# A change to a kernel

A Trainium2 kernel in raw Bass. Each change is traced through the code before it is run; then its result is given, and at the end why.

## The inputs

From the reference program:

~~~python
kernel_name = 'mk_conv_attn_hybrid_d2_conv_nchw512_r4_4478a4'
~~~

The reference program's inputs, by name, type and shape:

~~~text
x: float32 [2, 128, 16, 16]
L0_conv_log_A: float32 [16]
L0_conv_dt_w: float32 [16]
L0_conv_dt_b: float32 []
L0_conv_ln_w: float32 [16, 16]
L0_conv_ln_b: float32 [16, 16]
L1_attn_w_qkv: float32 [384, 128]
L1_attn_w_out: float32 [128, 128]
L1_attn_b_out: float32 [128]
~~~

## The kernel

This version passes the check below. Parts that the changes do not touch are left out, as marked.

~~~python
import math
from contextlib import ExitStack
import concourse.bass as bass
from concourse import mybir
F32 = mybir.dt.float32
F16 = mybir.dt.float16
BF16 = mybir.dt.bfloat16
U32 = mybir.dt.uint32
I32 = mybir.dt.int32
ALU = mybir.AluOpType
ACT = mybir.ActivationFunctionType
AX_X = mybir.AxisListType.X
P = 128
B, C, HW = 2, 128, 256
D = 16
HALVES = HW // P
NT = B * HALVES
ROWS = P // D
GROUP = C // 32
HEADS, HD = 8, 16
HG = 4
NG = B * HEADS // HG
VW = 32
EPS = 1e-5
FIELD = 1 << 16
DECAY = -math.log(0.9)
LO, OUT_LO, SHL, SHR = 16, 32, 39, 40
WIN = 4
LN_EXP_SET = 6
WARM_X, WARM_Z, WARM_SCAN, WARM_PV, WARM_OUT = 9, 1, 5, 5, 7
SHIFT_UNIT = 256.0
SHIFT_PAIR = 1.4451980835487744e+17
SP_CAP = 30.0
def conv_attn_ffn(nc, x, log_A, dt_w, dt_b, ln_w, ln_b, w_qkv, w_out, b_out, out):
    with ExitStack() as ctx:
        def sb(name, shape, dt=F32):
            return ctx.enter_context(nc.sbuf_tensor(name, shape, dt))
        def sem(name):
            return ctx.enter_context(nc.semaphore(name))
        x_sb = sb("x_sb", [P, B, HW])
        wqkv_sb = sb("wqkv_sb", [P, 3, P])
        wout_sb = sb("wout_sb", [P, P])
        wout_pad = sb("wout_pad", [P, 2, HG, VW])
        params = sb("params", [5, P])
        loga_bc = sb("loga_bc", [P, D])
        dtb_bc = sb("dtb_bc", [P, 1])
        bout_bc = sb("bout_bc", [P, P])
        wT = sb("wT", [P, 3, P])
        woutT = sb("woutT", [P, 2, P])
        pcol = sb("pcol", [P, 5])
        dtw_blocks = sb("dtw_blocks", [P, ROWS])
# ... lines 52 to 57 left out
        ident = sb("ident", [P, P])
        ident16 = sb("ident16", [P, P], F16)
        group_avg = sb("group_avg", [P, P])
        row_mask = sb("row_mask", [P, ROWS])
        qmk = sb("qmk", [P, HW], F16)
        index_less_16 = sb("index_less_16", [P, D])
        iota_i = sb("iota_i", [P, D])
# ... lines 65 to 98 left out
        qT, kT = stacks[:, 0, :, :], stacks[:, 1, :, :]
# ... lines 100 to 102 left out
        probs = sb("probs", [P, B * HEADS, HALVES, HW])
        pvq = sb("pvq", [P, NG, HW // VW, VW])
        rsum = sb("rsum", [P, NG, HW // VW])
        on = sb("on", [P, NG, HW // VW, VW])
# ... lines 107 to 117 left out
        neg_fm = sb("neg_fm", [P, NT])
        above = sb("above", [P, NT, SHR + 1])
        t3 = sb("t3", [P, NT, C])
        lift = sb("lift", [P, NT])
        turn = sb("turn", [P, NT])
        active = sb("active", [P, NT])
# ... lines 124 to 130 left out
        field = sb("field", [P, NT, 2], U32)
        mask_at = sb("mask_at", [P, 2])
        hot_at = sb("hot_at", [P, 2, D])
        hot = sb("hot", [P, NT, 2, D])
        ident2 = sb("ident2", [P, P], F16)
        eq2 = sb("eq2", [P, NT, 2, VW + WIN], F16)
        warm = sb("warm", [P, 512], BF16)
        y_sb = sb("y_sb", [P, B, HW])
        ps = ctx.enter_context(nc.psum_tensor("ps", [P, 8, 512], F32))
        xhT_ps, aT_ps, y0T_ps = ps[:, 0:2, 0:HW], ps[:, 2:6:2, 0:HW], ps[:, 3:6:2, 0:HW]
        w_ps = ps[:, 6, :]
        g_ps = ps[:, 7, 0:6].rearrange("p (b k) -> p b k", k=3)
        pcol_ps = ps[:, 5, 0:5]
        xcT_ps = ps[:, 2:6:2, 0:HW]
        z_ps = [ps[:, 3, HW + D * b:HW + D * (b + 1)] for b in range(B)]
        kb_ps = ps[:, 5, HW:HW + D]
        xtT_ps = ps[:, 0:6:5, 0:HW]
        qkv_ps = ps[:, 2:6, :]
        stacks_ps = [ps[:, bank, :].bitcast(F16).rearrange("p (o a t) -> p o a t", o=2, a=2) for bank in (6, 7, 6, 6)]
        s1_ps = [ps[:, 0, :], ps[:, 1, :]]
        s2_ps = [ps[:, 2:4, :], ps[:, 4:6, :]]
        woutT_ps = ps[:, 7, 0:2 * P]
        mT_ps = ps[:, 7, 0:HW // 2].bitcast(F16)
        pv_ps = [ps[:, bank, 0:HW] for bank in (6, 6, 6, 7)]
        proj_ps = [ps[:, 0, 0:HW].rearrange("p (t c) -> p t c", c=C), ps[:, 0:2, HW:HW + C]]
        y_ps = [ps[:, 4, 0:HW].rearrange("p (t c) -> p t c", c=C), ps[:, 4:6, HW:HW + C]]
        s_x = sem("x_in")
        s_wqkv, s_wout, s_params, s_bc, s_bout = sem("wqkv_in"), sem("wout_in"), sem("params_in"), sem("bc_in"), sem("bout_in")
        s_ident, s_gavg, s_consts, s_pad = sem("ident"), sem("gavg"), sem("consts"), sem("pads")
        s_pool = sem("pool_step")
        s_dve = sem("dve_step")
        s_act = sem("act_step")
        s_gst, s_gps, s_rsin, s_rs = sem("gstats"), sem("gavg_done"), sem("rs_in"), sem("rs_ready")
        s_y0c, s_negmu, s_xcv, s_xca, s_y0 = sem("y0_coefs"), sem("negmu"), sem("xc_dve"), sem("xc_act"), sem("y0_ready")
        s_xcTp, s_xcT, s_diag, s_kb = sem("xcT_done"), [sem(f"xcT{b}_ready") for b in range(B)], sem("diag_ready"), sem("kb_done")
        s_ones, s_zr = sem("ones_ready"), sem("z_ready")
        s_xhT, s_y0T, s_pcolT, s_wTp = sem("xhT_done"), sem("y0T_done"), sem("pcolT_done"), sem("wT_done")
        s_pcol, s_dtw, s_wT, s_ela = sem("pcol_ready"), sem("dtw_ready"), sem("wT_ready"), sem("expA_ready")
        s_xnv, s_xna, s_z = sem("xn_dve"), sem("xn_act"), sem("z_done")
        s_kz = sem("key_zeros")
        s_wmean, s_wc = sem("weight_means"), sem("centred_weights")
        s_warm = sem("warm_ready")
        s_scan, s_tst = sem("scan_done"), sem("tstats_ready")
# ... lines 174 to 182 left out
        s_s1, s_max, s_mp, s_mT = sem("s1_done"), sem("max_ready"), sem("mparts_ready"), sem("mT_done")
        s_mre, s_mro = sem("even_shifts"), sem("odd_shifts")
        s_s2, s_exp, s_pv, s_oT = sem("s2_done"), sem("exp_done"), sem("pv_done"), sem("oT_ready")
        s_pvq, s_rsum, s_on = sem("pvq_ready"), sem("rsum_ready"), sem("on_ready")
        s_wpad, s_wo, s_woT = sem("wout_padded"), sem("woutT_done"), sem("woutT_ready")
        s_proj, s_t2 = sem("proj_done"), sem("t2_ready")
        s_nfm, s_eqz = sem("t3_coefs"), sem("one_hots_zeroed")
        s_above, s_hot = sem("channels_tested"), sem("hot_fields_ready")
        s_fst = sem("last_fstats")
        s_t1b, s_fmv, s_frs = sem("t1b_ready"), sem("fvar_ready"), sem("frs_ready")
# ... lines 193 to 195 left out
        def twice(v):
            return v.rearrange("p (h d) -> p h d", d=HD).unsqueeze(2).broadcast_to([P, HEADS, 2, HD])
        def tiles(b):
            return range(HALVES * b, HALVES * (b + 1))
        def group_stacks(g, e):
            b, pair = g // 2, 2 * (g % 2)
            return stacks[:].rearrange("p o (a e) t -> p o a e t", e=2)[:, :, pair:pair + 2, e, HW * b:HW * (b + 1)]
        @block.sync
        def _(sp):
            xv = x.rearrange("b c h w -> c b (h w)")
            sp.dma_start(x_sb[:], xv).then_inc(s_x, 16)
            sp.dma_start(wqkv_sb[:], w_qkv.rearrange("(k p) h -> p k h", p=P)).then_inc(s_wqkv, 16)
            sp.dma_start(wout_sb[:], w_out).then_inc(s_wout, 16)
            yv = out.rearrange("b c h w -> c b (h w)")
            for b in range(B):
                sp.wait_ge(s_y[b], (1, HALVES)[b])
                sp.dma_start(yv[:, b, :], y_sb[:, b, :]).then_inc(s_out, 16)
            sp.wait_ge(s_out, 16 * B)
        @block.gpsimd
        def _(pool):
            given = {}
            def link(*many, s=s_pool):
                for ins in many:
                    given[s] = given.get(s, 0) + 1
                    ins.then_inc(s, 1)
                pool.wait_ge(s, given[s])
# ... lines 222 to 248 left out
            pool.wait_ge(s_diag, B)
            qv, kv = (m.rearrange("p (g a e) t -> p g a e t", a=2, e=2) for m in (qT, kT))
            for e in range(2):
                free = slice(P // 2 * (1 - e), P // 2 * (2 - e))
                pool.wait_ge(s_kz, e + 1)
                if e == 0:
                    pool.wait_ge(s_xnv, HALVES)
                    pool.wait_ge(s_wmean, 1)
                    pool.tensor_tensor(wc[:], wqkv_sb[:], wmean[:].unsqueeze(2).broadcast_to([P, 3, P]), ALU.subtract)\
                        .then_inc(s_wc, 1)
                    pool.wait_ge(s_wc, 1)
                for a in range(2):
                    row = P // 2 * (1 - e) + VW * a
                    link(pool.memset(kv[row:row + 2, :, a, e, :].bitcast(F32), SHIFT_PAIR), s=s_pad)
                link(pool.memset(qT.rearrange("p (a e) t -> p a e t", e=2)[free, :, e, :].bitcast(F32), 0.0), s=s_pad)
            def second_lows(t):
                pool.wait_ge(s_lo, t + 1)
                low = parts[:, t, :, :, 3, :]
                slot = parts[:, t, 0, :, 2, :]
                both = bass.AP(slot.tensor, slot.offset, [slot.ap[0], [HEADS * 4 * HD - HD, 2], [4 * HD, HEADS], [1, HD]])
                pool.tensor_copy(both, low).then_inc(s_dup, 1)
            second_lows(0)
            second_lows(1)
            pool.wait_ge(s_trs, 2)
            for t in tiles(1):
                pool.tensor_scalar(xt[:, t, :], t1[:, t, :], tmv[:, t, 0:1], trs[:, t:t + 1],
                                   ALU.subtract, ALU.mult).then_inc(s_xt, 1)
            pool.wait_ge(s_dup, 2)
            pool.wait_ge(s_xt, 2)
            link(pool.memset(wout_pad[:], 0.0))
            pool.wait_ge(s_wout, 16)
            pool.tensor_copy(wout_pad[:].rearrange("p g j w -> p (g j) w")[:, :, 0:HD],
                             wout_sb[:].rearrange("p (h d) -> p h d", d=HD)).then_inc(s_wpad, 1)
            link(pool.memset(mparts[:].bitcast(F32), 0.0), s=s_pad)
            pool.wait_ge(s_wpad, 1)
            link(pool.iota(qmk[:], pattern=[[1, HW]], base=0, channel_multiplier=-1,
                           allow_small_or_imprecise_dtypes=True))
            link(pool.tensor_scalar(qmk[:], qmk[:], 0.0, 0.0, ALU.max, ALU.add), s=s_consts)
            link(pool.iota(iota_i[:], pattern=[[1, D]], base=0, channel_multiplier=0,
                      allow_small_or_imprecise_dtypes=True), s=s_consts)
            link(pool.iota(index_less_16[:], pattern=[[1, D]], base=-D, channel_multiplier=0,
                      allow_small_or_imprecise_dtypes=True), s=s_consts)
            for k in range(2):
                link(pool.tensor_scalar(hot_at[:, k, :], iota_i[:], float(FIELD << 4 * k), 2.0, ALU.mult, ALU.add),
                     s=s_consts)
                link(pool.memset(mask_at[:, k:k + 1], float((FIELD << 4 * k) * (D - 1) + 2)), s=s_consts)
            link(pool.memset(flip[:].bitcast(F32), 0.0), s=s_consts)
            link(pool.tensor_scalar(ident2[:], ident16[:], 2.0, 0.0, ALU.mult, ALU.add), s=s_consts)
            pool.memset(eq2[:], 0.0).then_inc(s_eqz, 1)
            second_lows(2)
            second_lows(3)
            pool.wait_ge(s_bout, 16)
            for b in range(B):
                pool.wait_ge(s_t1, b + 1)
                for t in tiles(b):
                    pool.tensor_tensor(t1b[:, t, :], t1[:, t, :], bout_bc[:], ALU.add).then_inc(s_t1b, 1)
            for g in range(NG - 1):
                pool.wait_ge(s_rsum, g + 1)
                pool.tensor_tensor(on[:, g, :, :], pvq[:, g, :, :],
                                   rsum[:, g, :].unsqueeze(2).broadcast_to([P, HW // VW, VW]), ALU.mult)\
                    .then_inc(s_on, 1)
            for b in range(B):
                ts = slice(HALVES * b, HALVES * (b + 1))
                if b == 1:
                    pool.wait_ge(s_rsum, NG)
                    pool.tensor_tensor(on[:, NG - 1, :, :], pvq[:, NG - 1, :, :],
                                       rsum[:, NG - 1, :].unsqueeze(2).broadcast_to([P, HW // VW, VW]), ALU.mult)\
                        .then_inc(s_on, 1)
                pool.wait_ge(s_frs, b + 1)
                link(pool.tensor_scalar(neg_frs[:, ts], frs[:, ts], -1.0, 0.0, ALU.mult, ALU.add),
                     pool.tensor_scalar(one_frs[:, ts], frs[:, ts], 1.0, 0.0, ALU.add, ALU.add))
                pool.tensor_tensor(neg_fm[:, ts], fmv[:, ts, 0], neg_frs[:, ts], ALU.mult).then_inc(s_nfm, 1)
                pool.wait_ge(s_above, b + 1)
                link(pool.tensor_scalar(lift[:, ts], above[:, ts, SHL], 0.5, 0.5, ALU.mult, ALU.add))
                pool.tensor_tensor(hot[:, ts, :, :], hot_at[:].unsqueeze(1).broadcast_to([P, HALVES, 2, D]),
                                   lift[:, ts].unsqueeze(2).unsqueeze(3).broadcast_to([P, HALVES, 2, D]), ALU.mult)\
                    .then_inc(s_hot, 1)
        @block.scalar
        def _(act):
            act.add_instruction(mybir.InstLoadActFuncSet(name=nc.get_next_instruction_name(),
                                                         act_func_set_id=LN_EXP_SET, ins=[], outs=[]))
            lw = ln_w.rearrange("(t a) d -> t (a d)", t=HALVES)
            lb = ln_b.rearrange("(t a) d -> t (a d)", t=HALVES)
            act.dma_start(params[0:2, :], lw).then_inc(s_params, 16)
            act.dma_start(params[2:4, :], lb).then_inc(s_params, 16)
            act.dma_start(params[4:5, :].rearrange("p (r d) -> p r d", d=D),
                          dt_w.rearrange("(a r d) -> a r d", a=1, r=1).broadcast_to([1, ROWS, D]))\
               .then_inc(s_params, 16)
            act.dma_start(loga_bc[:], log_A.rearrange("(a d) -> a d", a=1).broadcast_to([P, D])).then_inc(s_bc, 16)
            act.dma_start(dtb_bc[:], dt_b.broadcast_to([P, 1])).then_inc(s_bc, 16)
            act.dma_start(bout_bc[:], b_out.rearrange("(a d) -> a d", a=1).broadcast_to([P, P])).then_inc(s_bout, 16)
            steps = [0]
            def link(ins):
                steps[0] += 1
                ins.then_inc(s_act, 1)
                act.wait_ge(s_act, steps[0])
            act.wait_ge(s_pcolT, 1)
            act.copy(pcol[:], pcol_ps).then_inc(s_pcol, 1)
# ... lines 347 to 351 left out
            link(act.activation(rs_ln[:], rs_in[:], ACT.Ln))
            act.activation(rs[:], rs_ln[:], ACT.Exp, scale=-0.5).then_inc(s_rs, 1)
            act.wait_ge(s_bc, 32)
            act.activation(exp_loga[:], loga_bc[:], ACT.Exp).then_inc(s_ela, 1)
            def y0_part(b):
                act.wait_ge(s_y0c, 2)
                act.activation(y0[:, b, :], x_sb[:, b, :], ACT.Identity, bias=neg_ms[:, b:b + 1],
                               scale=one_s[:, b:b + 1]).then_inc(s_y0, 1)
            y0_part(0)
            act.wait_ge(s_min, 1)
            link(act.activation(sp_exp[:], sp_min[:], ACT.Exp))
            act.activation(sp_ln[:], sp_exp[:], ACT.Ln, bias=1.0).then_inc(s_spl, 1)
            act.wait_ge(s_spa, 1)
            for b in range(B):
                act.activation(decay[:, b, :, :], sp_a[:, b, :].unsqueeze(2).broadcast_to([P, D, D]),
                               ACT.Exp, scale=-1.0).then_inc(s_dec, 1)
            y0_part(1)
            act.wait_ge(s_pcol, 1)
            act.wait_ge(s_xhT, 2)
            for h in range(HALVES):
                act.activation(xn[:, HALVES + h, :], xhT_ps[:, 1, P * h:P * (h + 1)], ACT.Identity,
                               bias=pcol[:, 2 + h:3 + h], scale=pcol[:, h:h + 1]).then_inc(s_xna, 1)
            act.wait_ge(s_wTp, 1)
            act.mul(wT[:, 0, :], w_ps[:, 0:P], 1.0 / (math.sqrt(HD) * DECAY)).then_inc(s_wT, 1)
            act.copy(wT[:, 1:3, :], w_ps[:, P:3 * P].rearrange("p (k h) -> p k h", k=2)).then_inc(s_wT, 1)
            def by_channel(b):
                act.wait_ge(s_xtTp, b + 1)
                act.copy(xtT[:, HW * b:HW * (b + 1)], xtT_ps[:, b, :]).then_inc(s_xtT, 1)
            def high_parts(t):
                act.wait_ge(s_qkv, t + 1)
                if t < HALVES:
                    act.activation(parts[:, t, :, :, 0, :].rearrange("p o h d -> p (o h) d"),
                                   qkv_ps[:, t, 0:2 * P].rearrange("p (g d) -> p g d", d=HD), ACT.Identity,
                                   scale=trs[:, t:t + 1]).then_inc(s_hi0, 1)
                    return
                act.copy(parts[:, t, 0, :, 0:2, :], twice(qkv_ps[:, t, 0:P])).then_inc(s_hi, 1)
                act.copy(parts[:, t, 1, :, 0:4:2, :], twice(qkv_ps[:, t, P:2 * P])).then_inc(s_hi, 1)
            def second_highs(t):
                act.wait_ge(s_hi0, t + 1)
                slot = parts[:, t, 0, :, 1, :]
                both = bass.AP(slot.tensor, slot.offset, [slot.ap[0], [HEADS * 4 * HD + HD, 2], [4 * HD, HEADS], [1, HD]])
                act.copy(both, parts[:, t, :, :, 0, :]).then_inc(s_hi1, 1)
            by_channel(0)
            for b in range(B):
                act.wait_ge(s_tmv, 2 * b + 2)
                link(act.activation(tln[:, 2 * b:2 * b + 2], tmv[:, 2 * b:2 * b + 2, 1], ACT.Ln, bias=EPS))
                act.activation(trs[:, 2 * b:2 * b + 2], tln[:, 2 * b:2 * b + 2], ACT.Exp, scale=-0.5)\
                   .then_inc(s_trs, 1)
                if b == 0:
# ... lines 401 to 405 left out
            def v_part(t):
                act.wait_ge(s_lo, t + 1)
                if t == 0:
                    act.wait_ge(s_pad, 1)
                values = qkv_ps[:, t, 2 * P:3 * P].rearrange("p (h d) -> p h d", d=HD)
                if t < HALVES:
                    act.activation(v_aug[:, t, :, 0:HD], values, ACT.Identity, scale=trs[:, t:t + 1]).then_inc(s_v, 1)
                else:
                    act.copy(v_aug[:, t, :, 0:HD], values).then_inc(s_v, 1)
            def even_stacks(g):
                act.wait_ge(s_stacks, g + 1)
                if g == 0:
                    for a in range(2):
                        act.copy(group_stacks(g, 0)[0:P // 2, :, a, :], stacks_ps[g][0:P // 2, :, a, :])\
                           .then_inc(s_even0, 1)
                    return
                act.copy(group_stacks(g, 0)[0:P // 2], stacks_ps[g][0:P // 2]).then_inc(s_even, 1)
            def even_shifts(g):
                act.wait_ge(s_mT, g + 1)
                act.copy(qT.rearrange("p (a e) t -> p a e t", e=2)[P // 2:P, 2 * (g % 2):2 * (g % 2) + 2, 0,
                                                                      HW * (g // 2):HW * (g // 2 + 1)],
                         mT_ps[P // 2:P, :].unsqueeze(1).broadcast_to([P // 2, 2, HW])).then_inc(s_mre, 1)
            def token_scale(b):
                act.wait_ge(s_fmv, 2 * b + 2)
                link(act.activation(fln[:, 2 * b:2 * b + 2], fmv[:, 2 * b:2 * b + 2, 1], ACT.Ln, bias=EPS))
                act.activation(frs[:, 2 * b:2 * b + 2], fln[:, 2 * b:2 * b + 2], ACT.Exp, scale=-0.5)\
                   .then_inc(s_frs, 1)
            def plus_normalised(b):
                act.wait_ge(s_nfm, b + 1)
                for t in tiles(b):
                    act.activation(t3[:, t, :], t2[:, t, :], ACT.Identity, bias=neg_fm[:, t:t + 1],
                                   scale=one_frs[:, t:t + 1]).then_inc(s_t3, 1)
            def exponentials(c):
                act.wait_ge(s_s2, c + 1)
                act.activation(probs[:, 2 * c:2 * c + 2, :, :].rearrange("p h k q -> p (h k q)"),
                               s2_ps[c % 2].rearrange("p a n -> p (a n)"), ACT.Exp, scale=DECAY)\
                   .then_inc(s_exp, 1)
            even_stacks(0)
            by_channel(1)
            even_stacks(1)
            high_parts(2)
            v_part(0)
            v_part(1)
            high_parts(3)
            act.wait_ge(s_wo, 1)
            act.copy(woutT[:].rearrange("p g c -> p (g c)"), woutT_ps).then_inc(s_woT, 1)
            v_part(2)
            v_part(3)
            even_shifts(0)
            even_stacks(2)
            exponentials(0)
            even_stacks(3)
            exponentials(1)
            for g in range(1, NG):
                even_shifts(g)
                if g == NG - 1:
                    token_scale(0)
                exponentials(2 * g)
                exponentials(2 * g + 1)
            plus_normalised(0)
            token_scale(1)
            act.wait_ge(s_yT, HALVES)
            act.copy(y_sb[:, 0, :].rearrange("p (t c) -> p t c", c=P), y_ps[0]).then_inc(s_y[0], 1)
            plus_normalised(1)
            act.wait_ge(s_yT, HALVES + 1)
            act.copy(y_sb[:, 1, 0:P], y_ps[1][:, 0, :]).then_inc(s_y[1], 1)
        @block.vector
        def _(dve):
            steps = [0]
            def link(*many):
                for ins in many:
                    steps[0] += 1
                    ins.then_inc(s_dve, 1)
                dve.wait_ge(s_dve, steps[0])
            dve.memset(warm[:], 0.0).then_inc(s_warm, 1)
            for e in range(2):
                free = slice(P // 2 * (1 - e), P // 2 * (2 - e))
                dve.memset(kT.rearrange("p (a e) t -> p a e t", e=2)[free, :, e, :], 0.0).then_inc(s_kz, 1)
            dve.memset(ones[:], 1.0).then_inc(s_ones, 1)
            dve.wait_ge(s_x, 16)
            link(*[dve.bn_stats(cst[:, b, :], x_sb[:, b, :]) for b in range(B)])
            link(*[dve.bn_aggr(cmv[:, b, 0:2], cst[:, b, :]) for b in range(B)])
            dve.tensor_scalar(negmu[:], cmv[:, :, 0], -1.0, None, ALU.mult).then_inc(s_negmu, 1)
            for b in range(B):
                dve.scalar_tensor_tensor(cmv[:, b, 2:3], cmv[:, b, 0:1], cmv[:, b, 0:1], cmv[:, b, 1:2],
                                         ALU.mult, ALU.add).then_inc(s_gst, 1)
            dve.tensor_scalar(xc[:, 0, :], x_sb[:, 0, :], cmv[:, 0, 0:1], None, ALU.subtract).then_inc(s_xcv, 1)
            dve.wait_ge(s_gps, 1)
            link(dve.tensor_copy(gmv[:], g_ps))
            link(*[dve.scalar_tensor_tensor(negvar[:, b:b + 1], gmv[:, b, 0:1], gmv[:, b, 0:1], gmv[:, b, 2:3],
                                            ALU.mult, ALU.subtract) for b in range(B)])
            link(dve.tensor_scalar(rs_in[:, 0, :], negvar[:], -1.0, EPS, ALU.mult, ALU.add))
            dve.scalar_tensor_tensor(rs_in[:, 1, :], rs_in[:, 0, :], EPS, cmv[:, :, 1], ALU.mult, ALU.add)\
               .then_inc(s_rsin, 1)
            dve.wait_ge(s_xcTp, 2)
            dve.tensor_copy(xcT[:, 1, :], xcT_ps[:, 1, :]).then_inc(s_xcT[1], 1)
            dve.wait_ge(s_rs, 1)
            dve.tensor_scalar(one_s[:], rs[:, 0, :], 1.0, None, ALU.add).then_inc(s_y0c, 1)
            dve.scalar_tensor_tensor(neg_ms[:], gmv[:, :, 0], -1.0, rs[:, 0, :], ALU.mult, ALU.mult)\
               .then_inc(s_y0c, 1)
# ... lines 506 to 517 left out
            def norm_channels(h):
                dve.wait_ge(s_pcol, 1)
                dve.wait_ge(s_xhT, 1)
                dve.tensor_scalar(xn[:, h, :], xhT_ps[:, 0, P * h:P * (h + 1)], pcol[:, h:h + 1], pcol[:, 2 + h:3 + h],
                                  ALU.mult, ALU.add).then_inc(s_xnv, 1)
            norm_channels(0)
            dve.wait_ge(s_spl, 1)
# ... lines 525 to 529 left out
            def scan(b):
                dve.wait_ge(s_aT, b + 1)
                dve.wait_ge(s_xna if b else s_xnv, 2)
                for t in tiles(b):
                    dve.tensor_tensor_scan(hs[:, t, :], aT_ps[:, b, P * (t % 2):P * (t % 2 + 1)], xn[:, t, :], 0.0,
                                           ALU.mult, ALU.add).then_inc(s_scan, 1)
            def add_y0(b):
                dve.wait_ge(s_y0T, b + 1)
                dve.wait_ge(s_scan, 2 * b + 2)
                dve.tensor_tensor(t1[:, 2 * b:2 * b + 2, :], y0T_ps[:, b, :].rearrange("p (t c) -> p t c", c=C),
                                  hs[:, 2 * b:2 * b + 2, :], ALU.add).then_inc(s_t1, 1)
                dve.wait_ge(s_t1, b + 1)
                for t in tiles(b):
                    dve.bn_stats(tst[:, t, :], t1[:, t, :]).then_inc(s_tst, 1)
            def aggregate(b):
                for t in tiles(b):
                    dve.wait_ge(s_tst, t + 1)
                    dve.bn_aggr(tmv[:, t, :], tst[:, t, :]).then_inc(s_tmv, 1)
# ... lines 548 to 567 left out
            def odd_stacks(g):
                dve.wait_ge(s_stacks, g + 1)
                if g == 0:
                    for a in range(2):
                        dve.tensor_copy(group_stacks(g, 1)[P // 2:P, :, a, :], stacks_ps[g][P // 2:P, :, a, :])\
                           .then_inc(s_odd0, 1)
                    return
                dve.tensor_copy(group_stacks(g, 1)[P // 2:P], stacks_ps[g][P // 2:P]).then_inc(s_odd, 1)
            def odd_shifts(g):
                dve.wait_ge(s_mT, g + 1)
                dve.tensor_copy(qT.rearrange("p (a e) t -> p a e t", e=2)[0:P // 2, 2 * (g % 2):2 * (g % 2) + 2, 1,
                                                                             HW * (g // 2):HW * (g // 2 + 1)],
                                mT_ps[0:P // 2, :].unsqueeze(1).broadcast_to([P // 2, 2, HW])).then_inc(s_mro, 1)
            def by_query(g):
                dve.wait_ge(s_pv, g + 1)
                dve.transpose(pvq[:, g, :, :].rearrange("p a w -> p (a w)"), pv_ps[g]).then_inc(s_pvq, 1)
            def invert(g):
                dve.wait_ge(s_pvq, g + 1)
                dve.reciprocal(rsum[:, g, :], pvq[:, g, :, HD]).then_inc(s_rsum, 1)
            def by_dim(g):
                dve.wait_ge(s_on, g + 1)
                dve.transpose(oT[:, g, :], on[:, g, :, :].rearrange("p a w -> p (a w)")).then_inc(s_oT, 1)
            def residual(b):
                if b == 1:
                    for t in tiles(1):
                        dve.wait_ge(s_proj, t)
                        dve.wait_ge(s_t1b, t + 1)
                        dve.tensor_tensor(t2[:, t, :], proj_ps[1][:, t - HALVES, :], t1b[:, t, :], ALU.add)\
                           .then_inc(s_t2, 1)
                        dve.wait_ge(s_t2, t)
                        dve.bn_stats(fst[:, t, :], t2[:, t, :]).then_inc(s_fst, 1)
                    return
                dve.wait_ge(s_proj, b + 1)
                dve.wait_ge(s_t1b, 2 * b + 2)
                dve.tensor_tensor(t2[:, 2 * b:2 * b + 2, :], proj_ps[b],
                                  t1b[:, 2 * b:2 * b + 2, :], ALU.add).then_inc(s_t2, 1)
            def token_stats(b):
                dve.wait_ge(s_t2, b + 1)
                if b == 0:
                    link(*[dve.bn_stats(fst[:, t, :], t2[:, t, :]) for t in tiles(b)])
                for t in tiles(b):
                    if b == 1:
                        dve.wait_ge(s_fst, t - 1)
                    dve.bn_aggr(fmv[:, t, :], fst[:, t, :]).then_inc(s_fmv, 1)
            def find_channels(b):
                ts = slice(HALVES * b, HALVES * (b + 1))
                dve.wait_ge(s_fmv, 2 * b + 2)
                link(dve.tensor_tensor(centred[:, ts, :], t2[:, ts, 0:SHR + 1],
                                       fmv[:, ts, 0].unsqueeze(2).broadcast_to([P, HALVES, SHR + 1]), ALU.subtract),
                     dve.tensor_scalar(bar[:, ts], fmv[:, ts, 1], EPS, 0.25, ALU.add, ALU.mult))
                link(dve.scalar_tensor_tensor(raised[:, ts, :], centred[:, ts, :], 0.0, centred[:, ts, :],
                                              ALU.max, ALU.mult))
                dve.tensor_tensor(above[:, ts, :], raised[:, ts, :],
                                  bar[:, ts].unsqueeze(2).broadcast_to([P, HALVES, SHR + 1]), ALU.is_gt)\
                   .then_inc(s_above, 1)
                dve.wait_ge(s_above, b + 1)
                one = above[:, ts, LO:LO + D]
                windows = bass.AP(one.tensor, one.offset, [one.ap[0], one.ap[1], [WIN, 3], [1, D]])
                link(dve.tensor_tensor(cand[:, ts, :, :], windows,
                                       index_less_16[:].unsqueeze(1).unsqueeze(1).broadcast_to([P, HALVES, 3, D]),
                                       ALU.mult),
                     dve.tensor_scalar(flip[:, ts, 2], above[:, ts, SHL], 15.0, None, ALU.add),
                     dve.scalar_tensor_tensor(turn[:, ts], above[:, ts, SHR], 0.5, above[:, ts, SHL], ALU.mult, ALU.max))
                link(dve.tensor_reduce(first[:, ts, :], cand[:, ts, :, :], AX_X, ALU.min),
                     dve.tensor_tensor(active[:, ts], turn[:, ts], above[:, ts, 0], ALU.mult))
            def look_up(b):
                ts = slice(HALVES * b, HALVES * (b + 1))
                link(dve.scalar_tensor_tensor(idx[:, ts, :], first[:, ts, :].bitcast(U32), 15, flip[:, ts, :],
                                              ALU.bitwise_and, ALU.bitwise_xor),
                     dve.tensor_tensor(mask[:, ts, :], mask_at[:].unsqueeze(1).broadcast_to([P, HALVES, 2]),
                                       active[:, ts].unsqueeze(2).broadcast_to([P, HALVES, 2]), ALU.mult))
                link(dve.scalar_tensor_tensor(val[:, ts], idx[:, ts, 1], 16.0, idx[:, ts, 0], ALU.mult, ALU.add))
                link(dve.tensor_tensor(shifted[:, ts], val[:, ts], idx[:, ts, 2], ALU.logical_shift_left))
            def one_hots(b):
                ts = slice(HALVES * b, HALVES * (b + 1))
                link(dve.scalar_tensor_tensor(field[:, ts, :], shifted[:, ts].unsqueeze(2).broadcast_to([P, HALVES, 2]), 3,
                                              mask[:, ts, :], ALU.bitwise_or, ALU.bitwise_and))
                dve.wait_ge(s_eqz, 1)
                dve.wait_ge(s_hot, b + 1)
                dve.tensor_tensor(eq2[:, ts, :, 0:D], hot[:, ts, :, :],
                                  field[:, ts, :].unsqueeze(3).broadcast_to([P, HALVES, 2, D]), ALU.is_equal)\
                   .then_inc(s_eq2, 1)
            def largest(h):
# ... lines 651 to 653 left out
                dve.tensor_reduce(negmax[:, g, :, quadrant], s1_ps[h % 2].rearrange("p (q k) -> p q k", q=HALVES),
                                  AX_X, ALU.max, negate=True).then_inc(s_max, 1)
                if h % HG == HG - 1:
                    dve.wait_ge(s_max, h + 1)
# ... lines 658 to 678 left out
            largest(7)
            odd_stacks(3)
            largest(8)
            odd_shifts(1)
            largest(9)
            by_query(0)
            largest(10)
            invert(0)
            largest(11)
            largest(12)
            by_dim(0)
            odd_shifts(2)
            largest(13)
            by_query(1)
            invert(1)
            largest(14)
            by_dim(1)
            largest(15)
            residual(0)
            odd_shifts(3)
            token_stats(0)
            by_query(2)
            invert(2)
            dve.wait_ge(s_consts, 9)
            find_channels(0)
            by_dim(2)
            look_up(0)
            by_query(3)
            invert(3)
            by_dim(3)
            one_hots(0)
            residual(1)
            token_stats(1)
            find_channels(1)
            look_up(1)
            one_hots(1)
            dve.wait_ge(s_yT, NT)
            dve.tensor_copy(y_sb[:, 1, P:HW], y_ps[1][:, 1, :]).then_inc(s_y[1], 1)
        @block.tensor
        def _(pe):
            def keep_warm(n, bank=0):
                for _ in range(n):
                    pe.matmul(ps[:, bank, :], warm[:, 0:P], warm[:], start=True, stop=True)
            pe.wait_ge(s_warm, 1)
            keep_warm(WARM_X)
            pe.wait_ge(s_ident, 1)
            pe.wait_ge(s_params, 48)
            pe.transpose(pcol_ps, params[:], ident[0:5, 0:5]).then_inc(s_pcolT, 1)
            pe.wait_ge(s_gavg, 2)
            pe.wait_ge(s_gst, B)
            pe.matmul(g_ps, group_avg[:], cmv[:], start=True, stop=True).then_inc(s_gps, 1)
            for b, s_xc in enumerate((s_xcv, s_xca)):
                pe.wait_ge(s_xc, 1)
# ... lines 732 to 737 left out
            pe.matmul(kb_ps, ones[:], wdb[:, HALVES:2 * HALVES, :].rearrange("p h r -> p (h r)"),
                      start=True, stop=True).then_inc(s_kb, 1)
            for b in range(B):
                pe.wait_ge(s_xcT[b], 1)
                for h in range(HALVES):
                    last = pe.matmul(z_ps[b][:, ROWS * h:ROWS * (h + 1)], xcT[:, b, P * h:P * (h + 1)], wdb[:, h, :],
                                     start=True, stop=True)
                last.then_inc(s_z, 1)
            for b in range(B):
# ... lines 747 to 751 left out
            def y0_by_token(b):
                pe.wait_ge(s_zr, B)
                pe.wait_ge(s_pcol, 1)
                pe.wait_ge(s_y0, b + 1)
                for h in range(HALVES):
                    last = pe.transpose(y0T_ps[:, b, P * h:P * (h + 1)], y0[:, b, P * h:P * (h + 1)],
                                        ident[:])
                last.then_inc(s_y0T, 1)
            def decays_by_token(b):
                pe.wait_ge(s_dec, b + 1)
                for h in range(HALVES):
                    last = pe.transpose(aT_ps[:, b, P * h:P * (h + 1)],
                                        decay[:, b, ROWS * h:ROWS * (h + 1), :].rearrange("p r c -> p (r c)"), ident[:])
                last.then_inc(s_aT, 1)
# ... lines 766 to 776 left out
            def by_channel(b):
                if b == 0:
                    pe.wait_ge(s_t1, 1)
                for t in tiles(b):
                    if b == 1:
                        pe.wait_ge(s_xt, t % 2 + 1)
                    last = pe.transpose(xtT_ps[:, b, P * (t % 2):P * (t % 2 + 1)], (t1, xt)[b][:, t, :], ident[:])
                last.then_inc(s_xtTp, 1)
            def qkv(t):
                b = t // HALVES
                pe.wait_ge(s_wT, 2)
                pe.wait_ge(s_t1, b + 1)
                pe.wait_ge(s_xtT, b + 1)
                pe.matmul(qkv_ps[:, t, 0:3 * P], xtT[:, P * t:P * (t + 1)],
                          wT[:, 0:3, :].rearrange("p k h -> p (k h)"), start=True, stop=True).then_inc(s_qkv, 1)
            by_channel(0)
            keep_warm(2, 7)
            qkv(0)
            qkv(1)
            keep_warm(WARM_SCAN, 7)
            pe.wait_ge(s_consts, 1)
            def transpose_stacks(g):
                b = g // 2
                pe.wait_ge(s_dup, HALVES * (b + 1))
                pe.wait_ge(s_hi1, HALVES)
                if g >= 2:
                    pe.wait_ge(s_even0 if g == 2 else s_even, 2)
                    pe.wait_ge(s_odd0 if g == 2 else s_odd, 2)
                for o in range(2):
                    for a in range(2):
# ... lines 807 to 812 left out
            def transpose_wout():
                pe.wait_ge(s_wpad, 1)
                pe.wait_ge(s_even, 1)
                pe.wait_ge(s_odd, 1)
                for g in range(2):
                    last = pe.transpose(woutT_ps[:, P * g:P * (g + 1)],
                                        wout_pad[:, g, :, :].rearrange("p j w -> p (j w)"), ident[:])
                last.then_inc(s_wo, 1)
            def scores_by_query(h):
                b, e = h // HEADS, h % HEADS
                if h < HG:
                    pe.wait_ge(s_even0, h // 2 + 1)
                    pe.wait_ge(s_odd0, h // 2 + 1)
                else:
                    pe.wait_ge(s_even, h // HG)
                    pe.wait_ge(s_odd, h // HG)
                if h == 0:
                    pe.wait_ge(s_pad, 7)
                if h >= 2:
                    pe.wait_ge(s_max, h - 1)
                for t in range(HALVES):
                    last = pe.matmul(s1_ps[h % 2][:, HW * t:HW * (t + 1)],
                                     qT[:, e, HW * b + P * t:HW * b + P * (t + 1)],
                                     kT[:, e, HW * b:HW * (b + 1)], start=True, stop=True)
                last.then_inc(s_s1, 1)
            def shift_rows(g):
                pe.wait_ge(s_mp, g + 1)
                if g == 0:
                    pe.wait_ge(s_woT, 1)
                else:
                    pe.wait_ge(s_mre, g)
                    pe.wait_ge(s_mro, g)
                for t in range(HALVES):
                    last = pe.transpose(mT_ps[:, P * t:P * (t + 1)],
                                        mparts[:, g, t, :, :].rearrange("p h w -> p (h w)"), ident16[:])
                last.then_inc(s_mT, 1)
            def scores_by_key(h):
                c, b, e = h // 2, h // HEADS, h % HEADS
                pe.wait_ge(s_mre if h % 2 == 0 else s_mro, h // HG + 1)
                if h % 2 == 0:
                    if c >= 2:
                        pe.wait_ge(s_exp, c - 1)
                    else:
                        pe.wait_ge(s_lo, HALVES * (c + 1))
                        pe.wait_ge(s_v, HALVES * (c + 1))
                        pe.wait_ge(s_consts, 2)
                for t in range(HALVES):
                    dst = s2_ps[c % 2][:, h % 2, HW * t:HW * (t + 1)]
                    pe.matmul(dst, kT[:, e, HW * b + P * t:HW * b + P * (t + 1)], qT[:, e, HW * b:HW * (b + 1)],
                              start=True, stop=False)
                    last = pe.matmul(dst[:, P * t:HW], ident16[:], qmk[:, 0:HW - P * t], start=False, stop=True)
                if h % 2 == 1:
                    last.then_inc(s_s2, 1)
            def values(g, t):
                b = g // 2
                if g == NG - 1:
                    pe.wait_ge(s_mre, NG)
                    pe.wait_ge(s_mro, NG)
                elif g > 0:
                    pe.wait_ge(s_pvq, g)
                else:
                    pe.wait_ge(s_odd, NG - 1)
                    pe.wait_ge(s_even, NG - 1)
                pe.wait_ge(s_exp, 2 * g + 2)
                for j in range(HG):
                    last = pe.matmul(pv_ps[g][VW * j:VW * (j + 1), :],
                                     v_aug[:, 2 * b + t, HG * (g % 2) + j, :], probs[:, HG * g + j, t, :],
                                     start=(t == 0), stop=(t == HALVES - 1))
                if t == HALVES - 1:
                    last.then_inc(s_pv, 1)
            def project(b, groups=range(2)):
                if b == 0:
                    pe.wait_ge(s_max, B * HEADS - 1)
                    steps = [(t, g) for t in range(HALVES) for g in groups]
                else:
                    pe.wait_ge(s_max, B * HEADS)
                    pe.wait_ge(s_t2, 1)
                    steps = [(t, g) for g in groups for t in range(HALVES)]
                for t, g in steps:
                    pe.wait_ge(s_oT, 2 * b + g + 1)
                    last = pe.matmul(proj_ps[b][:, t, :], oT[:, 2 * b + g, P * t:P * (t + 1)], woutT[:, g, :],
                                     start=(g == 0), stop=(g == 1), skip_group_check=True)
                    if b == 1 and g == 1:
                        last.then_inc(s_proj, 1)
                if b == 0:
                    last.then_inc(s_proj, 1)
            def output(b):
                if b == 0:
                    pe.wait_ge(s_exp, B * HEADS // 2)
                else:
                    pe.wait_ge(s_y[0], 1)
                def plain(t):
                    pe.wait_ge(s_t3, 2 * b + t + 1)
                    pe.matmul(y_ps[b][:, t, :], t3[:, 2 * b + t, :], ident[:], start=True, stop=False,
                              skip_group_check=True)
                def marked(t):
                    pe.wait_ge(s_consts, 10)
                    pe.wait_ge(s_eq2, b + 1)
                    flat = eq2[:, 2 * b + t, :, :].rearrange("p k w -> p (k w)")
                    for k in range(2):
                        last = pe.matmul(y_ps[b][OUT_LO:OUT_LO + VW, t, :], flat[:, VW * k:VW * (k + 1)], ident2[:],
                                         start=False, stop=(k == 1), skip_group_check=True)
                    last.then_inc(s_yT, 1)
                if b == 0:
                    for t in range(HALVES):
                        plain(t)
                        marked(t)
                else:
                    for t in range(HALVES):
                        plain(t)
                    for t in range(HALVES):
                        marked(t)
# ... lines 925 to 937 left out
            transpose_stacks(2)
            scores_by_key(0)
            scores_by_key(1)
            scores_by_query(6)
            scores_by_key(2)
            transpose_stacks(3)
            scores_by_query(7)
            scores_by_key(3)
            for g in range(2, NG):
                scores_by_query(HG * g)
                shift_rows(g - 1)
                scores_by_query(HG * g + 1)
                values(g - 2, 0)
                values(g - 2, 1)
                scores_by_query(HG * g + 2)
                scores_by_key(HG * g - 4)
                scores_by_key(HG * g - 3)
                scores_by_query(HG * g + 3)
                scores_by_key(HG * g - 2)
                scores_by_key(HG * g - 1)
            project(0)
            shift_rows(3)
            values(2, 0)
            values(2, 1)
            for h in range(HG * (NG - 1), HG * NG):
                scores_by_key(h)
            values(3, 0)
            values(3, 1)
            project(1, [0])
            keep_warm(WARM_PV, 2)
            project(1, [1])
            output(0)
            keep_warm(WARM_OUT, 2)
            output(1)
_INS = ["x", "L0_conv_log_A", "L0_conv_dt_w", "L0_conv_dt_b", "L0_conv_ln_w", "L0_conv_ln_b",
        "L1_attn_w_qkv", "L1_attn_w_out", "L1_attn_b_out"]
_OUTS = [((2, 128, 16, 16), "float32")]
def kernel(**inputs):
    import numpy as _np
    import concourse.bacc as _bacc
    from concourse import mybir as _mybir
    from concourse.bass_utils import run_bass_kernel_spmd as _run
    nc = _bacc.Bacc("TRN2", target_bir_lowering=False, num_devices=1)
    arrays, args = {}, []
    for name in _INS:
        a = _np.ascontiguousarray(inputs[name])
        if a.ndim == 0:
            a = a.reshape(1, 1)
        arrays[f"in_{name}_dram"] = a
        args.append(nc.dram_tensor(f"in_{name}_dram", a.shape, _mybir.dt.from_np(a.dtype), kind="ExternalInput").ap())
    for i, (shape, dtype) in enumerate(_OUTS):
        dt = _mybir.dt.from_np(_np.dtype(dtype))
        args.append(nc.dram_tensor(f"out_{i}_dram", shape, dt, kind="ExternalOutput").ap())
# ... lines 991 to 994 left out
~~~

## The check

Each version is built for the chip and then run in the instruction-level simulator with its race detector on. The run must end, and the outputs must be finite and agree with the reference within bounds. A version can fail by a data race, a semaphore race, a deadlock, NaN or inf, wrong values, a read of memory that it has not written, or a refusal by the build. The simulator fills memory that was never written with NaN and refuses most reads of bytes that still belong to an earlier tile.

## Change 1, to the kernel above

~~~diff
--- before.py
+++ after.py
@@ -27,7 +27,7 @@
 LO, OUT_LO, SHL, SHR = 16, 32, 39, 40
 WIN = 4
 LN_EXP_SET = 6
-WARM_X, WARM_Z, WARM_SCAN, WARM_PV, WARM_OUT = 9, 1, 5, 5, 7
+WARM_X, WARM_Z, WARM_SCAN, WARM_PV, WARM_OUT = 9, 1, 5, 3, 7
 SHIFT_UNIT = 256.0
 SHIFT_PAIR = 1.4451980835487744e+17
 SP_CAP = 30.0
@@ -149,6 +149,7 @@
         stacks_ps = [ps[:, bank, :].bitcast(F16).rearrange("p (o a t) -> p o a t", o=2, a=2) for bank in (6, 7, 6, 6)]
         s1_ps = [ps[:, 0, :], ps[:, 1, :]]
         s2_ps = [ps[:, 2:4, :], ps[:, 4:6, :]]
+        last_s2_ps = ps[:, 2:6, :]
         woutT_ps = ps[:, 7, 0:2 * P]
         mT_ps = ps[:, 7, 0:HW // 2].bitcast(F16)
         pv_ps = [ps[:, bank, 0:HW] for bank in (6, 6, 6, 7)]
@@ -288,6 +289,8 @@
                       allow_small_or_imprecise_dtypes=True), s=s_consts)
             link(pool.iota(index_less_16[:], pattern=[[1, D]], base=-D, channel_multiplier=0,
                       allow_small_or_imprecise_dtypes=True), s=s_consts)
+            second_lows(2)
+            second_lows(3)
             for k in range(2):
                 link(pool.tensor_scalar(hot_at[:, k, :], iota_i[:], float(FIELD << 4 * k), 2.0, ALU.mult, ALU.add),
                      s=s_consts)
@@ -295,34 +298,33 @@
             link(pool.memset(flip[:].bitcast(F32), 0.0), s=s_consts)
             link(pool.tensor_scalar(ident2[:], ident16[:], 2.0, 0.0, ALU.mult, ALU.add), s=s_consts)
             pool.memset(eq2[:], 0.0).then_inc(s_eqz, 1)
-            second_lows(2)
-            second_lows(3)
             pool.wait_ge(s_bout, 16)
             for b in range(B):
                 pool.wait_ge(s_t1, b + 1)
                 for t in tiles(b):
                     pool.tensor_tensor(t1b[:, t, :], t1[:, t, :], bout_bc[:], ALU.add).then_inc(s_t1b, 1)
-            for g in range(NG - 1):
+            def hot_fields(b):
+                ts = slice(HALVES * b, HALVES * (b + 1))
+                pool.wait_ge(s_above, b + 1)
+                link(pool.tensor_scalar(lift[:, ts], above[:, ts, SHL], 0.5, 0.5, ALU.mult, ALU.add))
+                pool.tensor_tensor(hot[:, ts, :, :], hot_at[:].unsqueeze(1).broadcast_to([P, HALVES, 2, D]),
+                                   lift[:, ts].unsqueeze(2).unsqueeze(3).broadcast_to([P, HALVES, 2, D]), ALU.mult)\
+                    .then_inc(s_hot, 1)
+            for g in range(NG):
+                if g == NG - 2:
+                    hot_fields(0)
                 pool.wait_ge(s_rsum, g + 1)
                 pool.tensor_tensor(on[:, g, :, :], pvq[:, g, :, :],
                                    rsum[:, g, :].unsqueeze(2).broadcast_to([P, HW // VW, VW]), ALU.mult)\
                     .then_inc(s_on, 1)
             for b in range(B):
                 ts = slice(HALVES * b, HALVES * (b + 1))
-                if b == 1:
-                    pool.wait_ge(s_rsum, NG)
-                    pool.tensor_tensor(on[:, NG - 1, :, :], pvq[:, NG - 1, :, :],
-                                       rsum[:, NG - 1, :].unsqueeze(2).broadcast_to([P, HW // VW, VW]), ALU.mult)\
-                        .then_inc(s_on, 1)
                 pool.wait_ge(s_frs, b + 1)
                 link(pool.tensor_scalar(neg_frs[:, ts], frs[:, ts], -1.0, 0.0, ALU.mult, ALU.add),
                      pool.tensor_scalar(one_frs[:, ts], frs[:, ts], 1.0, 0.0, ALU.add, ALU.add))
                 pool.tensor_tensor(neg_fm[:, ts], fmv[:, ts, 0], neg_frs[:, ts], ALU.mult).then_inc(s_nfm, 1)
-                pool.wait_ge(s_above, b + 1)
-                link(pool.tensor_scalar(lift[:, ts], above[:, ts, SHL], 0.5, 0.5, ALU.mult, ALU.add))
-                pool.tensor_tensor(hot[:, ts, :, :], hot_at[:].unsqueeze(1).broadcast_to([P, HALVES, 2, D]),
-                                   lift[:, ts].unsqueeze(2).unsqueeze(3).broadcast_to([P, HALVES, 2, D]), ALU.mult)\
-                    .then_inc(s_hot, 1)
+                if b == 1:
+                    hot_fields(b)
         @block.scalar
         def _(act):
             act.add_instruction(mybir.InstLoadActFuncSet(name=nc.get_next_instruction_name(),
@@ -435,6 +437,10 @@
                 for t in tiles(b):
                     act.activation(t3[:, t, :], t2[:, t, :], ACT.Identity, bias=neg_fm[:, t:t + 1],
                                    scale=one_frs[:, t:t + 1]).then_inc(s_t3, 1)
+            def last_exponentials(t):
+                act.wait_ge(s_s2, 2 * NG - 1 + t)
+                act.activation(probs[:, HG * (NG - 1):HG * NG, t, :], last_s2_ps[:, :, HW * t:HW * (t + 1)],
+                               ACT.Exp, scale=DECAY).then_inc(s_exp, 1)
             def exponentials(c):
                 act.wait_ge(s_s2, c + 1)
                 act.activation(probs[:, 2 * c:2 * c + 2, :, :].rearrange("p h k q -> p (h k q)"),
@@ -456,12 +462,14 @@
             exponentials(0)
             even_stacks(3)
             exponentials(1)
-            for g in range(1, NG):
+            for g in range(1, NG - 1):
                 even_shifts(g)
-                if g == NG - 1:
-                    token_scale(0)
                 exponentials(2 * g)
                 exponentials(2 * g + 1)
+            even_shifts(NG - 1)
+            last_exponentials(0)
+            last_exponentials(1)
+            token_scale(0)
             plus_normalised(0)
             token_scale(1)
             act.wait_ge(s_yT, HALVES)
@@ -697,14 +705,14 @@
             residual(0)
             odd_shifts(3)
             token_stats(0)
+            dve.wait_ge(s_consts, 9)
+            find_channels(0)
             by_query(2)
             invert(2)
-            dve.wait_ge(s_consts, 9)
-            find_channels(0)
+            by_query(3)
+            invert(3)
             by_dim(2)
             look_up(0)
-            by_query(3)
-            invert(3)
             by_dim(3)
             one_hots(0)
             residual(1)
@@ -863,6 +871,19 @@
                     last = pe.matmul(dst[:, P * t:HW], ident16[:], qmk[:, 0:HW - P * t], start=False, stop=True)
                 if h % 2 == 1:
                     last.then_inc(s_s2, 1)
+            def last_scores_by_key():
+                b = B - 1
+                pe.wait_ge(s_mre, NG)
+                pe.wait_ge(s_mro, NG)
+                pe.wait_ge(s_exp, B * HEADS // 2 - 2)
+                for t in range(HALVES):
+                    for a in range(HG):
+                        e = HEADS - HG + a
+                        dst = last_s2_ps[:, a, HW * t:HW * (t + 1)]
+                        pe.matmul(dst, kT[:, e, HW * b + P * t:HW * b + P * (t + 1)], qT[:, e, HW * b:HW * (b + 1)],
+                                  start=True, stop=False)
+                        last = pe.matmul(dst[:, P * t:HW], ident16[:], qmk[:, 0:HW - P * t], start=False, stop=True)
+                    last.then_inc(s_s2, 1)
             def values(g, t):
                 b = g // 2
                 if g == NG - 1:
@@ -873,7 +894,7 @@
                 else:
                     pe.wait_ge(s_odd, NG - 1)
                     pe.wait_ge(s_even, NG - 1)
-                pe.wait_ge(s_exp, 2 * g + 2)
+                pe.wait_ge(s_exp, 2 * g + 2 if g < NG - 1 else 2 * g + 1 + t)
                 for j in range(HG):
                     last = pe.matmul(pv_ps[g][VW * j:VW * (j + 1), :],
                                      v_aug[:, 2 * b + t, HG * (g % 2) + j, :], probs[:, HG * g + j, t, :],
@@ -958,13 +979,12 @@
             project(0)
             shift_rows(3)
             values(2, 0)
+            last_scores_by_key()
             values(2, 1)
-            for h in range(HG * (NG - 1), HG * NG):
-                scores_by_key(h)
             values(3, 0)
             values(3, 1)
+            keep_warm(WARM_PV, 2)
             project(1, [0])
-            keep_warm(WARM_PV, 2)
             project(1, [1])
             output(0)
             keep_warm(WARM_OUT, 2)
~~~

### Trace

1. The hunks in order.
 - `WARM_PV` goes from 5 to 3.
 - `last_s2_ps = ps[:, 2:6, :]` is a new view of PSUM banks 2 to 5, the same storage as both `s2_ps` entries.
 - Pool: `second_lows(2)` and `second_lows(3)` move ahead of the `hot_at` constants. The `lift`/`hot` code becomes `hot_fields(b)`; trip b=0 runs inside the `on` loop before g=2. The `on` product for g=3 joins that loop.
 - ACT: `last_exponentials(t)` replaces `exponentials(6)` and `exponentials(7)`, and `token_scale(0)` moves behind both calls.
 - DVE: `find_channels(0)` moves ahead of `by_query(2)`; `by_query(3)` and `invert(3)` move ahead of `by_dim(2)`.
 - PE: `last_scores_by_key` replaces `scores_by_key(12..15)` and sits between `values(2, 0)` and `values(2, 1)`. The `s_exp` wait for g=3 becomes `2 * g + 1 + t`, and `keep_warm(WARM_PV, 2)` moves before `project(1, [0])`.

2. Counts of `s_s2` and `s_exp`. `scores_by_key` now runs for h=0..11, giving six increments of `s_s2`. `last_scores_by_key` adds the seventh after t=0 and the eighth after t=1. ACT waits `2 * NG - 1 + t`, which is 7 and 8. `exponentials(0..5)` raise `s_exp` to 6 and the two new activations raise it to 8. `values(3, 0)` waits 7 and `values(3, 1)` waits 8, while `output(0)` waits `B * HEADS // 2` = 8. All counts agree.

3. Shapes and operands of the new activation. The output `probs[:, 12:16, t, :]` is [128, 4, 256], and the input `last_s2_ps[:, :, HW * t:HW * (t + 1)]` is [128, 4, 256] over four banks. ACT may read PSUM and write SBUF. Each matmul output is 256 fp32 values within one bank. Head index `e = HEADS - HG + a` gives 4..7 with b=1, which are heads 12..15, and `probs` index `HG * 3 + a` matches. The operands are legal and address the right heads.

4. Are banks 2 to 5 free when `last_scores_by_key` starts? It waits `s_exp` at `B * HEADS // 2 - 2` = 6, so `exponentials(5)` and all earlier ones have finished reading. `s_mre` and `s_mro` at NG cover the shift rows for g=3. The first pass, t=0, therefore starts on idle banks.

5. What separates the second pass from the first activation? At the end of t=0 the last matmul carries `last.then_inc(s_s2, 1)`, and the count becomes 7. That releases `act.wait_ge(s_s2, 2 * NG - 1 + t)` for t=0. ACT then reads columns 0:256 of banks 2, 3, 4 and 5 on all 128 partitions.
 PE has no wait inside `for t in range(HALVES)`. It goes straight to t=1, a=0, with `dst = last_s2_ps[:, 0, 256:512]`, which is bank 2 on all partitions. Banks 3, 4 and 5 follow.
 The columns differ, so no byte is shared. The banks and all four quadrants are the same, however.

6. Could another wait order that pair? The waits before the loop are `s_mre` 4, `s_mro` 4 and `s_exp` 6. None depends on `last_exponentials(0)`, whose increment would be `s_exp` = 7. The first PE wait for 7 is in `values(3, 0)`, after all of t=1 and after `values(2, 1)`. In the other direction, ACT waits only for count 7, not for t=1 to finish. Nothing orders the PE writes of t=1 against the ACT read of t=0.

7. Does this matter with disjoint columns? The Trainium skill's PSUM page says that a TensorE write and a ScalarE access in one bank × quadrant at the same time raise `PSUM_COLLISION`, disjoint columns included, and that the hardware does not arbitrate. Its rule is to guard by bank × quadrant, not by address.
 The old code met this rule here. `exponentials(c)` read two banks of `s2_ps[c % 2]`, and PE refilled them only after `pe.wait_ge(s_exp, c - 1)`. Other printed code separates by bank as well: `proj_ps[1]` puts its two token halves in banks 0 and 1, so DVE reads one half while PE writes the other.

8. Is an overlap probable in time, beyond being unordered? ACT reads 4 × 256 = 1024 elements per partition, about 0.85 µs at one element per cycle, plus fixed cost. PE's t=1 pass is eight short matmuls with no wait. If ACT reaches its wait before count 7, both start together on these banks. If ACT is late, the read may begin after t=1, but no instruction guarantees that.

9. `has_written` in the same banks. At t=1, `start=True` clears the bits of the whole bank, including columns 0:256. The t=0 group of that bank was already closed by its masking matmul with `stop=True`, and TensorE matmuls complete in program order. Data stays in place, so accumulation is not harmed.

10. `values(2, 0)` and `values(2, 1)` are now split. Their group is open in bank 6, while `last_scores_by_key` writes banks 2 to 5. Nothing between them starts a group in bank 6, so the sum survives.

11. `keep_warm(WARM_PV, 2)` overwrites bank 2. It follows `values(3, 1)`, which waited for `s_exp` 8, so both activations are done. This access is ordered.

12. Does Pool's earlier `second_lows(2)` close a cycle? It waits for `s_lo` 3, whose writer `low_parts` is left out. Printed prerequisites such as `xt` and `qmk` precede the new position on Pool. The moved constants are waited for at `dve.wait_ge(s_consts, 9)`, at PE's wait for 10 and, for `eq2`, at `dve.wait_ge(s_eqz, 1)`, all late. No printed line makes an earlier consumer wait for them.

13. DVE and Pool around `hot_fields(0)`. Pool waits for `s_above` 1, then `s_rsum` 3. DVE runs `find_channels(0)`, `by_query(2)`, `invert(2)`, `by_query(3)`, `invert(3)`, then `by_dim(2)` waiting for `s_on` 3. `find_channels(0)` needs `s_fmv` 2 from `token_stats(0)` just before it. `by_query(3)` needs `s_pv` 4, which PE reaches with `s_exp` 8, and neither last activation waits on DVE's later work. `one_hots(0)` waits for `s_hot` 1, given before `on` for g=2. There is no cycle.

14. ACT's tail. `token_scale(0)` needs `s_fmv` 2, Pool then gives `s_nfm` 1, and `plus_normalised(0)` proceeds. For b=1, Pool gives `s_nfm` 2 before `hot_fields(1)`. The order closes without a deadlock.

15. Weighing. Counts, shapes, slots and the moved blocks hold. One fault stands: the PE writes of t=1 into banks 2 to 5 are not ordered with the ACT read of t=0 from the same banks and quadrants. The forecast is a PSUM bank conflict reported as a data race. The remaining doubt is whether the detector judges disjoint columns by bank.

Verdict before the run: it fails with a data race (chance of passing: 21 in 100).

### Result

The version failed with a data race.

~~~text
PsumBankConflict: PSUM bank conflict (core 0): Activation READ(ps) and the earlier PE WRITE(ps) both use PSUM bank 2, partitions 0-31, and nothing orders them: the earlier instruction is PE instruction #208 and engine Activation is only synchronized with PE instructions through #206.
Prior Instruction I-942 :  PE Matmult out=[dt.float32@ps_set+1408:[[4096, 128], [1, 128]]] in=[dt.float16@qmk_set:[[256, 128], [1, 128]], dt.float16@ident16_set:[[128, 128], [1, 128]]] start_tensor_calc=False stop_tensor_calc=True tile_size=(128, 128) tile_position=(0, 0) 
Current Instruction I-294 : ACT Activation wait:S[s2_done]>=7 out=[dt.float32@probs_set+6144:[[8192, 128], [512, 4], [1, 256]]] in=[dt.float32@ps_set+1024:[[4096, 128], [512, 4], [1, 256]], 0, 0.10536051565782628, 0] func=ActivationFunctionType.Exp  update:S[exp_done]++1
~~~

## Trying a fix

Step 5 found this. The PE write at `ps_set+1408` is the `qmk` matmul of t=1, a=0, in columns 384:512 of bank 2; the activation, waiting for `s2_done` 7, reads from `ps_set+1024`. PE #208 lies beyond #206. Each half of t needs its own banks.

~~~diff
--- before.py
+++ after.py
@@ -150,5 +150,5 @@
         s1_ps = [ps[:, 0, :], ps[:, 1, :]]
         s2_ps = [ps[:, 2:4, :], ps[:, 4:6, :]]
-        last_s2_ps = ps[:, 2:6, :]
+        last_s2_ps = [v.rearrange("p a n -> p (a n)").rearrange("p (h q) -> p h q", q=HW) for v in s2_ps]
         woutT_ps = ps[:, 7, 0:2 * P]
         mT_ps = ps[:, 7, 0:HW // 2].bitcast(F16)
@@ -440,5 +440,5 @@
             def last_exponentials(t):
                 act.wait_ge(s_s2, 2 * NG - 1 + t)
-                act.activation(probs[:, HG * (NG - 1):HG * NG, t, :], last_s2_ps[:, :, HW * t:HW * (t + 1)],
+                act.activation(probs[:, HG * (NG - 1):HG * NG, t, :], last_s2_ps[t],
                                ACT.Exp, scale=DECAY).then_inc(s_exp, 1)
             def exponentials(c):
@@ -880,5 +880,5 @@
                     for a in range(HG):
                         e = HEADS - HG + a
-                        dst = last_s2_ps[:, a, HW * t:HW * (t + 1)]
+                        dst = last_s2_ps[t][:, a, :]
                         pe.matmul(dst, kT[:, e, HW * b + P * t:HW * b + P * (t + 1)], qT[:, e, HW * b:HW * (b + 1)],
                                   start=True, stop=False)
~~~

The t=0 pass and its activation now use banks 2 and 3, the t=1 pass banks 4 and 5, so PE can write one half while ACT reads the other. Four heads of 256 columns fill two banks exactly, and no count changes. Two groups share a bank, but each closes before the next starts, as before. The remaining risk is a second fault from the moved Pool and DVE blocks, whose orders recount without a cycle. Chance of passing: 89 in 100.

The patched version passed the check.

The run confirms that the patch cures the fault, and that the moved Pool and DVE blocks pass with it; it was not run on a chip. "Each half of t needs its own banks" is too strong: a PE wait for `s_exp` 7 before t=1 would also order the pair, without the overlap. The patch gives up no part of the change. The kept wait for 6 asks for more than banks 2 and 3 require at t=0, which is 5, but it holds nothing back: `values(2, 0)` just before it has already waited for `s_exp` 6.

## Why change 1 failed

The deciding rule is that two engines may not use one PSUM bank and partition group unordered, even in disjoint columns. It stands in the message and in the Trainium skill's PSUM page. Before the change, `s2_ps[c % 2]` with `pe.wait_ge(s_exp, c - 1)` kept it here.

A run on a chip would be harmed if the accesses overlap: the PSUM page reports collision errors and wrong read data (this kernel not run there).

The trace in hindsight. The forecast before the first run was right. Steps 5 and 6 decided it. Step 3 is false in "Each matmul output is 256 fp32 values": at t=1 the masking matmul writes `dst[:, P * t:HW]`, 128 values. That does not touch the finding. The result settles the doubt of step 15: the checker judges by bank and partitions. Step 12 rested partly on `low_parts`, which is left out. The pass of the patched version shows that the kept moves of `second_lows` and `hot_fields` do not fail the check.

To carry over. When a change splits work for an earlier release to another engine, check that the part being read and the part still being written lie in different PSUM banks or quadrants, not merely different columns, or that a wait orders the two accesses.
